# A change to a kernel

A Trainium2 kernel in raw Bass. Each change is traced through the code before it is run; then its result is given, and at the end why.

## The inputs

From the reference program:

~~~python
kernel_name = 'mk_gps_d2_gnn_r32_fb1e00'
~~~

The reference program's inputs, by name, type and shape:

~~~text
x: float32 [625, 512]
src: int32 [10000]
dst: int32 [10000]
L0_gnn_t0: float32 [1]
L0_gnn_mw1_0: float32 [512, 1024]
L0_gnn_mb1_0: float32 [1024]
L0_gnn_mlg_0: float32 [1024]
L0_gnn_mlb_0: float32 [1024]
L0_gnn_mw2_0: float32 [1024, 512]
L0_gnn_mb2_0: float32 [512]
L0_gnn_t1: float32 [1]
L0_gnn_mw1_1: float32 [512, 1024]
L0_gnn_mb1_1: float32 [1024]
L0_gnn_mlg_1: float32 [1024]
L0_gnn_mlb_1: float32 [1024]
L0_gnn_mw2_1: float32 [1024, 512]
L0_gnn_mb2_1: float32 [512]
L0_gnn_t2: float32 [1]
L0_gnn_mw1_2: float32 [512, 1024]
L0_gnn_mb1_2: float32 [1024]
L0_gnn_mlg_2: float32 [1024]
L0_gnn_mlb_2: float32 [1024]
L0_gnn_mw2_2: float32 [1024, 512]
L0_gnn_mb2_2: float32 [512]
L0_gnn_lng_1: float32 [512]
L0_gnn_lnb_1: float32 [512]
L0_gnn_lng_2: float32 [512]
L0_gnn_lnb_2: float32 [512]
L0_gnn_cw: float32 [1536, 512]
L0_gnn_cb: float32 [512]
L0_mix_qkv_w: float32 [512, 1536]
L0_mix_qkv_b: float32 [1536]
L0_mix_ln_g: float32 [512]
L0_mix_ln_b: float32 [512]
L0_mix_out_w: float32 [512, 512]
L0_mix_out_b: float32 [512]
L0_ffn_Wg: float32 [512, 8]
L0_ffn_W1: float32 [8, 512, 64]
L0_ffn_b1: float32 [8, 64]
L0_ffn_W2: float32 [8, 64, 512]
L0_ffn_b2: float32 [8, 512]
L1_gnn_W_e: float32 [8, 512, 64]
L1_gnn_W_r: float32 [8, 512, 64]
L1_gnn_a: float32 [8, 320]
L1_mix_W_qkv: float32 [1536, 512]
L1_mix_b_qkv: float32 [1536]
L1_mix_W_out: float32 [512, 512]
L1_mix_b_out: float32 [512]
L1_ffn_Wg: float32 [512, 8]
L1_ffn_bg: float32 [8]
L1_ffn_W1: float32 [8, 512, 64]
L1_ffn_b1: float32 [8, 64]
L1_ffn_W2: float32 [8, 64, 512]
L1_ffn_b2: float32 [8, 512]
L1_ffn_Ws1: float32 [512, 64]
L1_ffn_bs1: float32 [64]
L1_ffn_Ws2: float32 [64, 512]
L1_ffn_bs2: float32 [512]
~~~

## The kernel

This version passes the check below. Parts that the changes do not touch are left out, as marked.

~~~python
from contextlib import ExitStack
import concourse.bass as bass
from concourse import mybir
F32 = mybir.dt.float32
F16 = mybir.dt.float16
F32R = mybir.dt.float32r
I32 = mybir.dt.int32
U32 = mybir.dt.uint32
ALU = mybir.AluOpType
ACT = mybir.ActivationFunctionType
AX_X = mybir.AxisListType.X
RMAX = bass.bass_isa.ReduceOp.max
N, E, D = 625, 10000, 512
P = 125
NT = N // P
# ... lines 16 to 19 left out
H, HD = 8, 64
# ... lines 21 to 42 left out
WIDE = 96
WP = D + WIDE
HW = 4 * WIDE
# ... lines 46 to 52 left out
    at, out = 0, {}
# ... lines 54 to 70 left out
def psum_jobs():
# ... lines 72 to 96 left out
    for g in range(NT * H + LAG):
        if g < NT * H:
            jobs += [(("pair", g // H, g % H), "dve")]
        if g >= LAG:
            i, h = divmod(g - LAG, H)
# ... lines 102 to 113 left out
class PsumRing:
    SLOTS = 4
    def __init__(self, psum, filled, emptied):
        self.psum, self.filled_sem, self.emptied_sem = psum, filled, emptied
        self.place, self.nth, count = {}, [], {"act": 0, "dve": 0}
        self.at, self.before, last = [], [], {}
        for k, (name, who) in enumerate(psum_jobs()):
# ... lines 121 to 123 left out
            if name[0] == "pair":
# ... lines 125 to 135 left out
        before = self.before[self.place[name]]
# ... lines 137 to 147 left out
    def wait_emptied(self, eng, name):
        who, n = self.nth[self.place[name]]
        eng.wait_ge(self.emptied_sem[who], n)
# ... lines 151 to 157 left out
    def wait(self, n=None):
        self.eng.wait_ge(self.sem, self.n if n is None else n)
def build_gps(nc, a, out):
    with ExitStack() as ctx:
# ... lines 162 to 164 left out
        for at, end, name in ((0, 13824, None), (13824, 18944, "ex_low"), (18944, 29184, None),
                              (29184, 34304, "high_0"), (34304, 39424, "high_1"),
                              (39424, ARENA, None)):
# ... lines 168 to 172 left out
        def sig(name):
            if name not in signals:
                signals[name] = ctx.enter_context(nc.semaphore(name))
            return signals[name]
        ps = ctx.enter_context(nc.psum_tensor("ps", [128, 4096], F32))
        ring = PsumRing([ps[:, 1024 * s:1024 * (s + 1)] for s in range(4)], sig("psum_filled"),
                        {"act": sig("scalar_emptied"), "dve": sig("vector_emptied")})
# ... lines 180 to 185 left out
        ident = sb("ident", [128, 128])
# ... lines 187 to 237 left out
        high_0, high_1, low = (
# ... lines 239 to 241 left out
        ex_low, exm_low = low[:, 0], low[:, 1]
# ... lines 243 to 283 left out
        hea = view(11144, NT * H * (HD + 1) + WIDE - HD - 1, parts=P)
        hrx = view(36800, NT * H * HX, parts=P).rearrange("p (i h e) -> p i h e", i=NT, h=H)
        hr_high, hr_low = low[:, 0], low[:, 1]
# ... lines 287 to 315 left out
        S = view(34300, SCORED, N, parts=P)
# ... lines 317 to 344 left out
        smax = small[0:P, 744:744 + 24].rearrange("p (k h) -> p k h", h=H)
# ... lines 346 to 356 left out
        def _(sp):
# ... lines 358 to 436 left out
            for i in range(NT):
                if i == 2:
                    ring.wait_emptied(sp, ("y1", NT - 1))
                if i >= 3:
                    ring.wait_emptied(sp, ("pair", i - 3, H - 1))
# ... lines 442 to 459 left out
        def _(pool):
# ... lines 461 to 465 left out
            st.did(pool.memset(ident[:, :], 0.0))
            st.wait()
            pool.affine_select(out=ident[:, :], in_=ident[:, :], compare_op=ALU.not_equal, fill=1.0,
# ... lines 469 to 495 left out
            for i in range(NT):
                pool.wait_ge(sig("xn_ready"), i + 1)
                st.did(pool.tensor_scalar(exm[:, i, :], xn[:, i, :], 0.0, 1e-7, ALU.max, ALU.add))
                st.wait()
                pool.tensor_scalar(ex[:, i, :], exm[:, i, :], tcol[0:P, 0:1], None, ALU.mult)\
                    .then_inc(sig("messages_ready"), 1)
            largest_exponent(0)
            for i in range(NT):
                pool.wait_ge(sig("ex_ready"), i + 1)
                pool.tensor_tensor(exm[:, i, :], exm[:, i, :], ex[:, i, :], ALU.mult)\
                    .then_inc(sig("exm_ready"), 1)
                pool.wait_ge(sig("exm_ready"), i + 1)
                pool.tensor_tensor(ex_low[:, i, :], ex[:, i, :], high[0][:, 0, i, :].bitcast(F32),
                                   ALU.subtract).then_inc(sig("ex_low_ready"), 1)
            leave_exm_low(0)
            for i in range(NT):
                pool.wait_ge(sig("square_sums"), i + 1)
                pool.tensor_tensor(rn[:, 2 * H * i:2 * H * (i + 1)],
                                   nrm2[:, 2 * H * i:2 * H * (i + 1)],
                                   minus_half[:, 0:1].to_broadcast([P, 2 * H]),
                                   ALU.pow).then_inc(sig("rnorm_ready"), 1)
                pool.wait_ge(sig("k_abs"), i + 1)
                st.did(pool.tensor_tensor(k3[:, i, :], k3[:, i, :], qk[:, i, D:], ALU.mult))
                st.wait()
                pool.tensor_tensor(k3[:, i, :], k3[:, i, :], qk[:, i, D:], ALU.mult)\
                    .then_inc(sig("k_cubed"), 1)
            rsqrt_ln(NT)
            for l in range(LAYERS):
                lagged(lambda i: rsqrt_ln(), lambda i: None, lambda i: rsqrt_ln() if l else None)
                if l + 1 < LAYERS:
                    largest_exponent(l + 1)
                    leave_exm_low(l + 1)
            rsqrt_ln(2 * NT)
            pool.iota(edge_iota32, pattern=[[1, N]], base=0, channel_multiplier=0,
                      allow_small_or_imprecise_dtypes=True).then_inc(sig("edge_iota_ready"), 1)
            for i in range(NT):
                pool.wait_ge(sig("hr_high_ready"), i + 1)
                pool.tensor_tensor(hr_low[:, i, :].rearrange("p (h e) -> p h e", h=H),
                                   hrx[:, i, :, 0:HD],
                                   hr_high[:, i, :].bitcast(F32)
                                   .rearrange("p (h e) -> p h e", h=H),
                                   ALU.subtract).then_inc(sig("hr_low_ready"), 1)
            pool.wait_ge(sig("table_stored"), 32 * NT)
            pool.wait_ge(sig("pairs_filled"), 16 * 2 * (NP // 128))
            def gather(g):
                for rows, ends in ((gs, srci), (gd, dsti)):
                    pool.indirect_dma_start(
                        out=rows[:, g % GATHERS, :], out_offset=None, in_=table,
                        in_offset=bass.IndirectOffsetOnAxis(ap=ends[:, 2 * g:2 * g + 1], axis=0)
                    ).then_inc(sig(f"gathered_{g % GATHERS}"), 16)
            def scatter(g, n):
                t = 2 * g + n
                pool.wait_ge(sig("product_scored" if n else "gather_scored"), g + 1)
                if g:
                    pool.wait_ge(sig(f"scattered_{n}"), 16 * g)
                pool.indirect_dma_start(
                    out=pairs[n], out_offset=bass.IndirectOffsetOnAxis(
                        ap=pairi[:, t:t + 1], axis=0),
                    in_=sc[:, t % SCORES, :], in_offset=None
                ).then_inc(sig(f"scattered_{n}"), 16)
            pool.wait_ge(sig("tmp_free"), 1)
            pool.wait_ge(sig("spare_loaded"), 32)
            for g in range(GATHERS):
                gather(g)
            for g in range(TURNS):
                scatter(g, 0)
# ... lines 562 to 575 stand in the diff
                    pool.wait_ge(sig("pair_exp"), g + 1)
                    if (g + 1) // H + 1 < NT:
                        pool.wait_ge(sig("merged"), H + g + 2)
                    elif g + 1 < NT * H:
                        pool.wait_ge(sig("bias_ready"), g + 2)
                    Sg = S[:, g % SCORED, :]
                    pool.tensor_tensor(Sg, Sg, counts[:, i, 0:N].bitcast(F32),
                                       ALU.mult).then_inc(sig("pair_weighted"), 1)
                j, left = divmod(g - LAG - SUM_LAG - STATS_LAG, H)
                if 0 <= j < NT and left == H - 1:
                    rsqrt_ln()
                j, h = divmod(g - LAG - SUM_LAG, H)
                if 0 <= j < NT and h % 4 == 3:
                    b = h // 4
                    pool.wait_ge(sig("sums_used"), 2 * j + b + 1)
# ... lines 591 to 598 stand in the diff
            def turn(name, src_of, widths, at_of=None):
                slot = ring.claim(pe, name)
                for k, n in enumerate(widths):
                    at = at_of(k)
                    src = src_of(k)
                    rows = src.shape[0]
                    last = pe.transpose(slot[0:n, at:at + rows], src, ident[0:rows, 0:rows])
                ring.filled(last)
            def product(slot, m, lhsT_of, rhs_of, ks, n, extra=None):
                for lo in range(0, n, 512):
                    hi = min(lo + 512, n)
                    for k in range(ks):
                        last = mm(slot[0:m, lo:hi], lhsT_of(k), rhs_of(k)[:, lo:hi],
                                  start=(k == 0), stop=(k == ks - 1))
                return last
            def halves_product(slot, m, lhsT_of, rhs_of, ks, n):
                at, cut = across_banks(n).start, n // 2
                for lo, hi in ((0, cut), (cut, n)):
                    for k in range(ks):
                        last = mm(slot[0:m, at + lo:at + hi], lhsT_of(k), rhs_of(k)[:, lo:hi],
                                  start=(k == 0), stop=(k == ks - 1))
                return last
            def nodes(t, i):
                return lambda k: t[:, k, P * i:P * (i + 1)]
            pe.wait_ge(sig("zeros_ready"), 1)
            for n, (lo, hi) in enumerate(CHUNKS):
                if n:
                    pe.wait_ge(sig("raw_copied"), n)
                for i in range(NT):
                    mm(ps[0:P, 512 * i:512 * i + HALF], iota16z[:, 0:P], iota16z[:, 0:HALF],
                       start=True, stop=False, skip_group_check=True)
                with pe.Fori(lo, hi) as it:
                    for k in range(ONE_HOTS):
                        pe.wait_ge(sig("one_hots_ready"),
                                   it * (3 * ONE_HOTS // 2) + k + 1 + k // 2 + 1)
                        if k % 2:
                            pe.wait_ge(sig("scalar_hots_ready"),
                                       it * (ONE_HOTS // 2) + (k + 1) // 2)
                        for i in range(NT):
                            last = mm(ps[0:P, 512 * i:512 * i + HALF],
                                      one_hot[:, k, 0, P * i:P * (i + 1)],
                                      one_hot[:, k, 1, 0:HALF], start=False, stop=False,
                                      skip_group_check=True)
                        last.then_inc(sig("one_hots_used"), 1)
            pe.wait_ge(sig("raw_copied"), len(CHUNKS))
            def turn_xn(n, tiles=range(NT)):
                for i in tiles:
                    pe.wait_ge(sig("xn_ready"), NT * n + i + 1)
                    turn(("xnT", n, i), lambda k: xn[:, i, 128 * k:128 * (k + 1)], [128] * KC,
                         four_to_bank)
            pe.wait_ge(sig("ident_ready"), 1)
            turn_xn(0)
            pe.wait_ge(sig("mix0_loaded"), 48)
            for i in range(NT):
                ring.wait_emptied(pe, ("xnT", 0, i))
                slot = ring.claim(pe, ("qk", i))
                ring.filled(product(slot, P, nodes(xnT, i), lambda k: wqkv[:, k, :], KC, 2 * D))
            for i in range(NT):
                slot = ring.claim(pe, ("v", i))
                ring.filled(product(slot, P, nodes(xnT, i), lambda k: wqkv[:, k, 2 * D:], KC, D))
            def head_at(h):
                return 512 * (h // 4) + WIDE * (h % 4)
            def mix0():
                pe.wait_ge(sig("kf_ready"), NT)
                pe.wait_ge(sig("va_ones"), 2)
                slot = ring.claim(pe, ("kv",))
                for h in range(H):
                    at = head_at(h)
                    for i in range(NT):
                        v0 = (HD + 1) * (H * i + h)
                        last = mm(slot[:, at:at + WIDE], kf[:, i, 128 * h:128 * (h + 1)],
                                  va[:, v0:v0 + WIDE], start=(i == 0), stop=(i == NT - 1),
                                  skip_group_check=True)
# ... lines 672 to 676 left out
                def attend(i):
# ... lines 678 to 680 left out
                    for h in range(H):
                        at = head_at(h)
                        last = mm(slot[0:P, at:at + WIDE], qfT[:, i % 2, P * h:P * (h + 1)],
                                  kv[:, (HD + 1) * h:(HD + 1) * h + WIDE], start=True, stop=True,
                                  skip_group_check=True)
# ... lines 686 to 696 left out
            for l in range(LAYERS):
# ... lines 698 to 701 left out
                for j in range(KC):
                    for n, (name, low) in enumerate((("den", ex_low), ("num", exm_low))):
                        slot = ring.claim(pe, (name, l, j))
                        for b in range(2):
                            for part in (high[l][:, n], low):
                                for i in range(NT):
                                    last = mm(slot[:, 512 * b:512 * b + HALF],
                                              part[:, i, 128 * j:128 * (j + 1)],
                                              counts[:, i, HALF * b:HALF * (b + 1)],
                                              start=(part is not low and i == 0),
                                              stop=(part is low and i == NT - 1))
# ... lines 713 to 717 left out
                def widen(i):
                    slot = ring.claim(pe, ("u", l, i))
                    for k in range(KC):
                        if i == 0:
                            pe.wait_ge(sig("hT_ready"), KC * l + k + 1)
                        for lo in range(0, HID, 512):
                            last = mm(slot[0:P, lo:lo + 512], nodes(hT, i)(k),
# ... lines 725 to 760 left out
            def out_f0(i):
                slot = ring.claim(pe, ("f0o", i))
                ring.wait_emptied(pe, ("f0T", i))
                for k in range(KC):
                    mm(slot[0:P, 0:D], fT[:, i % 2, P * k:P * (k + 1)], f0w2[:, k, :],
                       start=(k == 0), stop=False)
                ring.filled(mm(slot[0:P, 0:D], twos[:, :], f0b2, start=False, stop=True))
# ... lines 768 to 774 left out
            def edge_turn(e):
# ... lines 776 to 778 left out
                for i in range(NT):
                    last = mm(turned[0:P, 128 * i:128 * i + P],
# ... lines 781 to 783 left out
            def edge_product(e):
# ... lines 785 to 788 left out
                for part in (hr_high, hr_low):
                    for i in range(NT):
                        last = mm(product_at[0:P, at:at + D], hotsT[e % 2][:, i, :],
# ... lines 792 to 805 left out
            def context():
                slot = ring.claim(pe, ("ctx",))
                ring.wait_emptied(pe, ("kn", KC - 1))
                ring.wait_emptied(pe, ("v1", NT - 1))
                for j in range(KC):
                    for i in range(NT):
                        last = mm(slot[:, 128 * j:128 * (j + 1)], kn[:, i, 128 * j:128 * (j + 1)],
                                  v1[:, i, 128 * j:128 * (j + 1)], start=(i == 0),
                                  stop=(i == NT - 1), skip_group_check=True)
                ring.filled(last)
            def attended(j):
                ring.wait_emptied(pe, ("ctx",))
                slot = ring.claim(pe, ("oT", j))
                ring.filled(halves_product(slot, 128, lambda k: ctxb[:, j, :],
                                           lambda k: qT[:, j, :], 1, N))
            def mix1_project(i):
                ring.wait_emptied(pe, ("oT", KC - 1))
                pe.wait_ge(sig("wo1_loaded"), 32)
                slot = ring.claim(pe, ("y1", i))
                ring.filled(product(slot, P, nodes(oT, i), lambda k: wo1[:, k, :], KC, D))
            ring.wait_emptied(pe, ("hre", NT - 1))
            pe.wait_ge(sig("hrx_ready"), NT)
            edge_turn(0)
            pe.wait_ge(sig("hr_low_ready"), NT)
            pe.wait_ge(sig("mix1_loaded"), 32)
            for e in range(PROJECTED[-1] + 1):
                if e + 1 < TURNS:
                    edge_turn(e + 1)
                if e < TURNS:
                    edge_product(e)
                if e in KEYS:
                    key_or_query("kT", D, KEYS.index(e))
                if e in QUERIES:
                    key_or_query("qT", 0, QUERIES.index(e))
                if e in VALUES:
                    value(VALUES.index(e))
                if e in KEYS_TURNED:
                    key_turned(KEYS_TURNED.index(e))
                if e == CONTEXT:
                    context()
                if e in ATTENDED:
                    attended(ATTENDED.index(e))
                if e in ROWS_TURNED:
                    h = ROWS_TURNED.index(e)
                    turn(("rT", h), lambda k: hrx[:, k, h, :], [HX] * NT, lambda k: 128 * k)
                if e in PROJECTED:
                    mix1_project(PROJECTED.index(e))
            pe.wait_ge(sig("gather_scored"), TURNS)
            pe.wait_ge(sig("product_scored"), TURNS)
            ring.wait_emptied(pe, ("rT", H - 1))
            sums = ring.psum[3]
            for g in range(NT * H + LAG + TURNED_LAG):
                i, h = divmod(g, H)
                if i < NT:
                    slot = ring.claim(pe, ("pair", i, h))
                    ring.filled(halves_product(slot, P, lambda k: lhsx[:, h, P * i:P * (i + 1)],
                                               lambda k: rhsx[:, h, :], 1, N))
                i, h = divmod(g - LAG, H)
                if 0 <= i < NT:
                    pe.wait_ge(sig("pair_weighted"), i * H + h + 1)
                    turn(("exT", i, h), lambda k: S[:, (g - LAG) % SCORED, P * k:P * (k + 1)], [P] * NT,
                         lambda k: 128 * k)
                i, h = divmod(g - LAG - TURNED_LAG, H)
                if 0 <= i < NT:
# ... lines 870 to 876 stand in the diff
                                  exTh[:, (i * H + h) % TURNED, P * k:P * (k + 1)],
                                  hea[:, v0:v0 + WIDE], start=(k == 0), stop=(k == NT - 1),
                                  skip_group_check=True)
                    last.then_inc(sig("head_summed"), 1)
            pe.wait_ge(sig("sums_used"), 2 * NT)
            turn_xn(3)
            pe.wait_ge(sig("f1_loaded"), 64)
            for i in range(NT):
                slot = ring.claim(pe, ("f1", i))
                ring.wait_emptied(pe, ("xnT", 3, i))
                ring.filled(halves_product(slot, P, nodes(xnT, i), lambda k: f1w[:, k, :], KC, WP))
            KX = HD + H + 1
            def turn_f1(i):
                pe.wait_ge(sig("g1_ready"), i + 1)
                turn(("f1T", i), lambda k: g1[:, i, 128 * k:min(128 * (k + 1), WX + 1)],
                     [128] * KC + [KX], four_to_bank)
            def out_f1(i):
                slot = ring.claim(pe, ("f1o", i))
                ring.wait_emptied(pe, ("f1T", i))
                for k in range(KC):
                    mm(slot[0:P, 0:D], g1T[:, i % 2, P * k:P * (k + 1)], f1w2[:, k, :],
                       start=(k == 0), stop=False)
                ring.filled(mm(slot[0:P, 0:D], g1T[0:KX, i % 2, 512:512 + P], f1w3,
                               start=False, stop=True))
            lagged(turn_f1, out_f1)
        @block.scalar
        def _(act):
            st = Steps(act, sig("scalar_step"))
            def copy(dst, src):
                return act.activation(dst, src, ACT.Copy)
            def empty_turned(name, dst, n, k=KC):
                slot = ring.wait_filled(act, name)
                ring.emptied(copy(dst, slot[0:128, 0:k * P].rearrange("p (k n) -> p k n", k=k)),
                             name)
            def xn_turned(n):
                for i in range(NT):
                    empty_turned(("xnT", n, i), xnT[:, :, P * i:P * (i + 1)], P)
            def one_hots(it, k):
                static = isinstance(it, int) and it == 0
                t = slice(k, k + 1) if static else bass.ds(it * ONE_HOTS + k, 1)
                if not static:
                    act.wait_ge(sig("one_hots_used"), it * ONE_HOTS + (k + 1 - ONE_HOTS))
                act.activation(far[:, k // 2, 0:HALF], iota16[:, 0:HALF], ACT.Abs,
                               bias=neg_dstm[:, t]).then_inc(sig("far_ready"), 1)
                act.wait_ge(sig("far_ready"), it * (ONE_HOTS // 2) + (k + 1) // 2)
                act.activation(one_hot[:, k, 1, 0:HALF], far[:, k // 2, 0:HALF], ACT.Relu,
                               scale=neg_dstw[:, t], bias=dstw[:, t])\
                    .then_inc(sig("scalar_hots_ready"), 1)
            def one_hot_turns(lo, hi):
                with act.Fori(lo, hi) as it:
                    for k in range(1, ONE_HOTS, 2):
                        one_hots(it, k)
            def exponentials(l, tiles=range(NT)):
                act.wait_ge(sig("zneg_ready"), l + 1)
                for i in tiles:
                    act.activation(high[l][:, 0, i, :], ex[:, i, :], ACT.Exp,
                                   bias=zneg[0:P, :]).then_inc(sig("ex_high"), 1)
                    act.wait_ge(sig("ex_high"), NT * l + i + 1)
                    act.activation(ex[:, i, :], ex[:, i, :], ACT.Exp, bias=zneg[0:P, :])\
                       .then_inc(sig("ex_ready"), 1)
            def high_of_exm(l):
                for i in range(NT):
                    act.wait_ge(sig("exm_ready"), NT * l + i + 1)
                    act.activation(high[l][:, 1, i, :], exm[:, i, :], ACT.Copy)\
                       .then_inc(sig("exm_high"), 1)
            def copy_counts(n):
                act.wait_ge(sig("one_hots_used"), CHUNKS[n][1] * ONE_HOTS)
                if n:
                    act.wait_ge(sig("unpacked"), n)
                act.activation(raw, ps[0:P, 0:512 * NT].rearrange("p (i n) -> p i n", i=NT)
                               [:, :, 0:HALF], ACT.Copy).then_inc(sig("raw_copied"), 1)
# ... lines 948 to 1055 left out
                slot = ring.wait_filled(act, ("hre", i))
                act.activation(hrx[:, i, :, 0:HD],
                               slot[0:P, D:2 * D].rearrange("p (h e) -> p h e", h=H), ACT.Copy)\
                   .then_inc(sig("hr_copied"), 1)
                act.activation(hr_high[:, i, :], slot[0:P, D:2 * D], ACT.Copy)\
                   .then_inc(sig("hr_high_ready"), 1)
            def edge_turned(e):
                act.wait_ge(sig("edge_turned"), e + 1)
                if e >= 2:
                    act.wait_ge(sig("edge_product"), e - 1)
                act.activation(hotsT[e % 2], ring.psum[2][0:P, 0:128 * NT]
                               .rearrange("p (i n) -> p i n", i=NT)[:, :, 0:P], ACT.Copy)\
                   .then_inc(sig("hotsT_ready"), 1)
            def kq_turned(name, dst, bias, j):
                slot = ring.wait_filled(act, (name, j))
                ring.emptied(act.activation(dst[:, j, :], slot[:, across_banks(N)], ACT.Identity,
                                            bias=col(bias, j)), (name, j))
            def k_exponential(j):
                act.wait_ge(sig("kmax_ready"), j + 1)
                act.activation(ek[:, j, :], ek[:, j, :], ACT.Exp, bias=kmax[:, j:j + 1],
                               accum_out=ksum[:, j:j + 1]).then_inc(sig("ek_ready"), 1)
            def k_natural(j):
                ring.wait_emptied(act, ("v1", NT - 1))
                slot = ring.wait_filled(act, ("kn", j))
                ring.emptied(copy(kn[:, :, 128 * j:128 * (j + 1)],
                                  slot[0:P, 0:NT * 128].rearrange("p (i c) -> p i c", i=NT)),
                             ("kn", j))
            def out_turned(j):
                slot = ring.wait_filled(act, ("oT", j))
                ring.emptied(copy(oT[:, j, :], slot[:, across_banks(N)]), ("oT", j))
            def rows_turned(h):
                if h == 0:
                    act.wait_ge(sig("rhsx_terms"), 1)
                slot = ring.wait_filled(act, ("rT", h))
                rows = slot[0:HX, 0:128 * NT].rearrange("p (i n) -> p i n", i=NT)[:, :, 0:P]
                act.activation(rhsx[:, h, :].rearrange("p (i n) -> p i n", i=NT), rows,
                               ACT.Identity, scale=not_last, bias=ident[0:HX, HX - 1:HX])
                ring.emptied(act.activation(lhsx[:, h, :].rearrange("p (i n) -> p i n", i=NT),
                                            rows, ACT.Identity, scale=prdx_of(0, h),
                                            bias=prdx_of(1, h)), ("rT", h))
            for e in range(TURNS + 1):
                if e < TURNS:
                    edge_turned(e)
                if e - 1 in KEYS:
                    kq_turned("kT", ek, "k_b", KEYS.index(e - 1))
                if e - 1 in QUERIES:
                    kq_turned("qT", qT, "q_b", QUERIES.index(e - 1))
                if e - 3 in KEYS:
                    k_exponential(KEYS.index(e - 3))
                if e - 1 in KEYS_TURNED:
                    k_natural(KEYS_TURNED.index(e - 1))
                if e - 1 in ATTENDED:
                    out_turned(ATTENDED.index(e - 1))
                if e - 1 in ROWS_TURNED:
                    rows_turned(ROWS_TURNED.index(e - 1))
            for g in range(NT * H + LAG + SUM_LAG):
                if LAG <= g < NT * H + LAG:
                    i, h = divmod(g - LAG, H)
                    slot = ring.wait_filled(act, ("exT", i, h))
                    if g - LAG >= TURNED:
                        act.wait_ge(sig("head_summed"), g - LAG - TURNED + 1)
                    ring.emptied(copy(exTh[:, (g - LAG) % TURNED, :].rearrange("p (k n) -> p k n", k=NT),
                                      slot[0:P, 0:NT * 128].rearrange("p (k n) -> p k n", k=NT)
                                      [:, :, 0:P]), ("exT", i, h))
# ... lines 1120 to 1126 stand in the diff
                j, h = divmod(g - LAG - SUM_LAG, H)
                if 0 <= j < NT and h % 4 == 3:
                    b = h // 4
                    act.wait_ge(sig("sums_inverted"), 2 * j + b + 1)
                    if j:
                        act.wait_ge(sig("heads_added"), 2 * (j - 1) + b + 1)
                    for n in range(4):
                        at = 512 * b + WIDE * n
                        last = act.activation(otmp[:, HD * (4 * b + n):HD * (4 * b + n + 1)],
                                              ring.psum[3][0:P, at:at + HD], ACT.Copy,
                                              scale=rden[:, 4 * b + n:4 * b + n + 1])
                    last.then_inc(sig("sums_used"), 1)
            xn_turned(3)
            for i in range(NT):
                for n, (lo, hi) in enumerate(GATES):
                    if i == (0, 1)[n]:
                        act.wait_ge(sig("f1_gap"), n + 1)
                        act.activation(p12[:, 0, lo:hi], p12[:, 1, lo:hi], ACT.Exp)\
                            .then_inc(sig("f1_exp"), 1)
                if i >= 2:
                    ring.wait_filled(act, ("f1o", i - 2))
                slot = ring.wait_filled(act, ("f1T", i))
                copy(g1T[:, i % 2, 0:KC * P], slot[:, 0:KC * P])
                ring.emptied(copy(g1T[0:HD + H + 1, i % 2, 512:512 + P],
                                  slot[0:HD + H + 1, 512:512 + P]), ("f1T", i))
        @block.vector
        def _(v):
            st = Steps(v, sig("vector_step"))
            TT, TS, STT = v.tensor_tensor, v.tensor_scalar, v.scalar_tensor_tensor
            lns, lns_done = [0], [0]
            def ln_stats(parts):
                i = lns[0] % NT
                lns[0] += 1
                for n, part in enumerate(parts):
                    st.did(v.bn_stats(stat[:, 12 * i + 6 * n:12 * i + 6 * (n + 1)], part))
                st.wait()
                st.did(v.bn_aggr(mv[:, i, :], stat[:, 12 * i:12 * i + 6 * len(parts)]))
                st.wait()
                TS(mv[:, i, 1:2], mv[:, i, 1:2], LN_EPS, None, ALU.add)\
                    .then_inc(sig("variance_ready"), 1)
            def ln_apply(dst, src):
                i = lns_done[0] % NT
                lns_done[0] += 1
                v.wait_ge(sig("rstd_ready"), lns_done[0])
                return TS(dst, src, mv[:, i, 0:1], rstd[:, i:i + 1], ALU.subtract, ALU.mult)
            def stats_of_x(i):
                ln_stats([x[:, i, :]])
            def normed_x(i):
                ln_apply(xn[:, i, :], x[:, i, :]).then_inc(sig("xn_ready"), 1)
            st.did(v.memset(iota16z[:, :], 0.0))
            st.wait()
            v.memset(zmax, -3e38).then_inc(sig("zeros_ready"), 1)
            v.wait_ge(sig("edges_loaded"), 32)
            st.did(v.tensor_copy(srcf, srci[0:P, :]))
            st.did(v.tensor_copy(dstf, dsti[0:P, :]))
            v.wait_ge(sig("pool_step"), 1)
            st.did(v.tensor_copy(iota16, iotai))
            st.wait()
            st.did(STT(out=pairf, in0=srcf, scalar=float(N), in1=dstf, op0=ALU.mult, op1=ALU.add))
            st.wait()
            v.wait_ge(sig("spare_rows"), 1)
            st.did(v.tensor_copy(pairi[0:P, :], pairf))
            st.did(TS(above, dstf, float(HALF), None, ALU.is_ge))
            st.wait()
            st.did(STT(out=dstm, in0=above, scalar=-float(HALF), in1=dstf, op0=ALU.mult,
                       op1=ALU.add))
            st.did(TS(dstw, above, PACK - 1, 1.0, ALU.mult, ALU.add))
            st.wait()
            TS(neg_dstm, dstm, -1.0, None, ALU.mult).then_inc(sig("hot_terms_ready"), 1)
            TS(neg_dstw, dstw, -1.0, None, ALU.mult).then_inc(sig("hot_terms_ready"), 1)
            def one_hots(k, t):
                TS(one_hot[:, k, 0, :], iota16, srcf[:, t], None, ALU.is_equal)\
                    .then_inc(sig("one_hots_ready"), 1)
                if k % 2 == 0:
                    TS(one_hot[:, k, 1, 0:HALF], iota16[:, 0:HALF], dstm[:, t], dstw[:, t],
                       ALU.is_equal, ALU.mult).then_inc(sig("one_hots_ready"), 1)
# ... lines 1203 to 1209 left out
            def messages(l, i):
                st.did(TS(exm[:, i, :], (xl if l else xn)[:, i, :], 0.0, 1e-7, ALU.max, ALU.add))
                st.wait()
                st.did(TS(ex[:, i, :], exm[:, i, :], tcol[0:P, l:l + 1], None, ALU.mult))
                st.wait()
                st.did(v.reduce_max(zt[:, i:i + 1], ex[:, i, :], AX_X))
            def largest_exponent(l):
# ... lines 1217 to 1219 left out
                TS(zneg, zall, -1.0, HEADROOM, ALU.mult, ALU.add).then_inc(sig("zneg_ready"), 1)
            def weigh(l, i):
                v.wait_ge(sig("ex_ready"), NT * l + i + 1)
                TT(exm[:, i, :], exm[:, i, :], ex[:, i, :], ALU.mult).then_inc(sig("exm_ready"), 1)
# ... lines 1224 to 1227 left out
            def unpack(n):
                v.wait_ge(sig("raw_copied"), n + 1)
                st.did(TS(upper, raw, 1 / PACK, (1 - PACK / 2) / PACK, ALU.mult, ALU.add))
# ... lines 1231 to 1233 left out
                st.did(STT(out=raw, in0=upper, scalar=-PACK, in1=raw, op0=ALU.mult, op1=ALU.add))
# ... lines 1235 to 1263 left out
            def heads(slot, parts=P):
                return slot[0:parts, :].rearrange("p (b n) -> p b n", b=2)[:, :, 0:HW]\
# ... lines 1266 to 1291 left out
            def scaled(s, name):
                for i in range(NT):
                    TT(th[:, i, D * s:D * (s + 1)].rearrange("p (g e) -> p g e", e=HD),
                       qk[:, i, D * s:D * (s + 1)].rearrange("p (g e) -> p g e", e=HD),
                       rn[:, 16 * i + H * s:16 * i + H * (s + 1)].unsqueeze(2)
                       .to_broadcast([P, H, HD]), ALU.mult).then_inc(sig(name), 1)
# ... lines 1298 to 1300 left out
            TT(tn, nrm2, rn, ALU.mult).then_inc(sig("norms_ready"), 1)
# ... lines 1302 to 1305 left out
            def aggregate(l, j):
# ... lines 1307 to 1311 left out
                if KC * l + j >= 2:
                    ring.wait_emptied(v, ("num", *divmod(KC * l + j - 2, KC)))
# ... lines 1314 to 1318 left out
                ring.emptied(TT(r2, r2, halves(slot), ALU.mult), ("num", l, j))
# ... lines 1320 to 1324 left out
            st.did(TS(pw, pw, 1.5, 0.75, ALU.mult, ALU.add))
            def feature(f, m, i):
# ... lines 1327 to 1329 left out
                return TT(o, o, b, ALU.mult)
# ... lines 1331 to 1337 left out
            ring.emptied(TS(kv[:, 0:H * (HD + 1)].rearrange("p (b h e) -> p b h e", b=2, h=4),
                            heads(slot, 128), 1.0 / N, None, ALU.mult), ("kv",))
            st.wait()
            for i in range(NT):
                v.wait_ge(sig("q_logs"), i + 1)
                TT(q2[:, i, :].rearrange("p (h e) -> p h e", h=H),
                   q2[:, i, :].rearrange("p (h e) -> p h e", h=H),
                   pw[:, i, :].unsqueeze(2).to_broadcast([P, H, HD]),
                   ALU.mult).then_inc(sig("q_powers"), 1)
# ... lines 1347 to 1350 left out
            def divide_heads(dst, slot, eps):
# ... lines 1352 to 1357 left out
                return TT(dst.rearrange("p (b h e) -> p b h e", b=2, h=4), s[:, :, :, 0:HD],
                          r.unsqueeze(3).to_broadcast([P, 2, 4, HD]), ALU.mult)
# ... lines 1360 to 1371 left out
            for l in range(LAYERS):
# ... lines 1373 to 1379 left out
                for i in range(NT + 2):
# ... lines 1381 to 1399 left out
                    if j >= 0:
                        if l:
                            st.did(ln_apply(y, y))
                            st.wait()
                            st.did(TT(y, y, lngr, ALU.mult))
# ... lines 1405 to 1407 left out
                            STT(out=xl[:, j, :], in0=y, scalar=0.0, in1=xl[:, j, :],
# ... lines 1409 to 1443 left out
            def two_weights(gap, exp, n):
# ... lines 1445 to 1453 left out
                st.did(TT(p12[:, 0, t], p12[:, 0, t], p12[:, 2, t], ALU.mult))
                st.wait()
            def fg_in(i):
                ring.wait_emptied(v, ("f0", i))
                for n, t in ((2, fg1), (0, fg2)):
                    STT(out=t[:, i, :], in0=fh[:, i, :], scalar=p12[:, n, i:i + 1],
                        in1=f0b1r, op0=ALU.mult, op1=ALU.add).then_inc(sig("f0_in"), 1)
# ... lines 1461 to 1485 left out
            flat = hea[:, 0:NT * H * (HD + 1)]
            hea4 = flat.rearrange("p (i h e) -> p i h e", i=NT, h=H)
            st.did(v.memset(flat.rearrange("p (g e) -> p g e", e=HD + 1)[:, :, HD:HD + 1], 1.0))
            st.did(v.memset(hea[:, NT * H * (HD + 1):], 0.0))
            st.did(TT(ar[:, 3, :], ar[:, 3, :], ar[:, 0, :], ALU.subtract))
            st.wait()
            st.did(TS(ar[:, 0, :], ar[:, 0, :], 2.0, None, ALU.mult))
            st.wait()
            for i in range(NT):
# ... lines 1495 to 1501 left out
                for n, t in ((2, he_i), (1, he_i), (3, hr_i)):
                    st.did(TT(tmp[:, n - 1, :].rearrange("p (h e) -> p h e", h=H), t,
                              ar[:, n, :].rearrange("p (h e) -> p h e", h=H), ALU.mult))
# ... lines 1505 to 1516 left out
            for n in range(2):
                st.did(v.tensor_copy(prdx[HD:HX, n, :],
                                     ident[HD:HX, HX - 1 - n:HX - n].to_broadcast([2, H])))
            TS(not_last, ident[0:HX, HX - 1:HX], -1.0, 1.0, ALU.mult, ALU.add)\
# ... lines 1521 to 1526 left out
            st.did(TS(minus_ident, ident[0:P, 0:P], -1.0, None, ALU.mult))
# ... lines 1528 to 1536 left out
            def context():
# ... lines 1538 to 1542 left out
                for j in range(KC):
                    for g in range(2):
                        r = slice(HD * g, HD * (g + 1))
                        last = TS(ctxb[r, j, HD * g:HD * (g + 1)],
                                  slot[r, 128 * j + HD * g:128 * j + HD * (g + 1)],
                                  krec[r, j:j + 1], None, ALU.mult)
# ... lines 1549 to 1555 left out
            def one_hots_of_edges(e):
# ... lines 1557 to 1562 left out
                STT(out=edge_hots[e % 2][:, 1, :], in0=edge_iota, scalar=edge_srcf[:, t],
                    in1=edge_hots[e % 2][:, 0, :], op0=ALU.is_equal, op1=ALU.subtract)\
                    .then_inc(sig("edge_hots_ready"), 1)
            def weighted_rise(dst, src, name):
                STT(out=dst, in0=src, scalar=0.0, in1=ar[:, 0, :], op0=ALU.max,
                    op1=ALU.mult).then_inc(sig(name), 1)
            def score(src, g, n):
                t = 2 * g + n
                if t >= SCORES:
                    v.wait_ge(sig(f"scattered_{n}"), 16 * ((t - SCORES) // 2 + 1))
                v.tensor_reduce(sc[0:P, t % SCORES, :], src.rearrange("p (h e) -> p h e", h=H),
                                AX_X, ALU.add)\
                    .then_inc(sig("product_scored" if n else "gather_scored"), 1)
            one_hots_of_edges(0)
            one_hots_of_edges(1)
            for g in range(TURNS):
                k, dif = g % GATHERS, difs[g % 2]
                if g + 2 < TURNS:
                    one_hots_of_edges(g + 2)
                if g >= 2:
                    v.wait_ge(sig("product_scored"), g - 1)
                v.wait_ge(sig("edge_product"), g + 1)
                weighted_rise(dif, ring.psum[3][0:P, 512 * (g % 2):512 * (g % 2) + D],
                              "product_weighted")
                v.wait_ge(sig(f"gathered_{k}"), 32 * (g // GATHERS + 1))
                TT(gd[0:P, k, :], gd[0:P, k, :], gs[0:P, k, :], ALU.subtract)\
                    .then_inc(sig("differences"), 1)
                v.wait_ge(sig("product_weighted"), g + 1)
                score(dif, g, 1)
                v.wait_ge(sig("differences"), g + 1)
                weighted_rise(gd[0:P, k, :], gd[0:P, k, :], "gather_weighted")
                v.wait_ge(sig("gather_weighted"), g + 1)
                score(gd[0:P, k, :], g, 0)
                if g - 2 in KEYS:
                    k_largest(KEYS.index(g - 2))
                if g - 1 in VALUES:
                    values(VALUES.index(g - 1))
                if g - 1 == CONTEXT:
                    context()
                if g - 1 in PROJECTED:
                    mix1_out(PROJECTED.index(g - 1))
            def prdx_of(n, h):
                at = KC * (h % 2) + h // 2
                return prdx[0:HX, n, at:at + 1]
            for i, turn in enumerate(PROJECTED):
                if turn >= TURNS - 1:
                    mix1_out(i)
            def merge(i, k):
                if k == 0:
                    v.wait_ge(sig(f"pairs_loaded_{i % 3}"), 16 * (i // 3 + 1))
                if k % 4 == 0:
                    v.wait_ge(sig(f"stage_loaded_{k // 4}"), 16 * (i + 1))
                part = slice(N * k, N * (k + 1))
                TT(pt[i % 3][0:P, part], pt[i % 3][0:P, part], stage[0:P, part],
                   ALU.max).then_inc(sig("merged"), 1)
            for k in range(H):
                merge(0, k)
            for g in range(NT * H + LAG + SUM_LAG + NORM_LAG):
                i, h = divmod(g, H)
                if i < NT:
                    if h == 0:
                        v.wait_ge(sig("merged"), H * (i + 1))
                    p3 = pt[i % 3][0:P, :].rearrange("p (d h) -> p d h", h=H)
                    Sg = S[:, g % SCORED, :]
                    if g >= SCORED:
                        ring.wait_filled(v, ("exT", *divmod(g - SCORED, H)))
                    slot = ring.wait_filled(v, ("pair", i, h))
                    ring.emptied(v.tensor_tensor_reduce(
# ... lines 1631 to 1636 stand in the diff
                        merge(i + 1, h)
                j, h = divmod(g - LAG - SUM_LAG, H)
                if 0 <= j < NT and h % 4 == 3:
                    b = h // 4
                    v.wait_ge(sig("head_summed"), j * H + h + 1)
                    s4 = ring.psum[3][0:P, 512 * b:512 * b + HW]\
                        .rearrange("p (h e) -> p h e", h=4)
                    r = rden[:, 4 * b:4 * (b + 1)]
                    if j:
                        v.wait_ge(sig("sums_used"), 2 * (j - 1) + b + 1)
                    st.did(TS(r, s4[:, :, HD], 1e-16, None, ALU.add))
                    st.wait()
                    v.reciprocal(r, r).then_inc(sig("sums_inverted"), 1)
                j, left = divmod(g - LAG - SUM_LAG - STATS_LAG, H)
                if 0 <= j < NT and left == H - 1:
                    v.wait_ge(sig("heads_added"), 2 * (j + 1))
                    stats_of_x(j)
                j, left = divmod(g - LAG - SUM_LAG - NORM_LAG, H)
                if 0 <= j < NT and left == H - 1:
                    normed_x(j)
            v.wait_ge(sig("f1_loaded"), 64)
            def f1_in(i):
                slot = ring.wait_filled(v, ("f1", i))
                at = across_banks(WP).start
                ring.emptied(TT(g1[:, i, 0:WX], slot[0:P, at:at + WX], f1r, ALU.add), ("f1", i))
                ring.wait_emptied(v, ("f1", i))
                st.did(v.tensor_copy(lg8[:, i, :], g1[:, i, WX - H:WX]))
                st.wait()
                st.did(v.max(top8[:, i, :], lg8[:, i, :]))
                st.wait()
                st.did(v.max_index(idx8[:, i, :], top8[:, i, :], lg8[:, i, :]))
                st.wait()
                st.did(v.tensor_copy(idf8[:, i, :], idx8[:, i, :]))
            def g1_of(i):
                comb = g1[:, i, WX - H:WX]
                st.did(TS(comb, io8, idf8[:, i, 1:2], p12[:, 0, i:i + 1], ALU.is_equal, ALU.mult))
                st.did(TS(lg8[:, i, :], io8, idf8[:, i, 0:1], p12[:, 2, i:i + 1],
                          ALU.is_equal, ALU.mult))
                st.wait()
                st.did(TT(comb, comb, lg8[:, i, :], ALU.add))
                st.did(TS(g1[:, i, D:D + HD], g1[:, i, D:D + HD], 0.0, 0.5, ALU.max, ALU.mult))
                st.did(v.memset(g1[:, i, WX:WX + 1], 0.5))
                st.wait()
                h3 = g1[:, i, 0:D].rearrange("p (h e) -> p h e", h=H)
                STT(out=h3, in0=h3, scalar=0.0, in1=comb.unsqueeze(2).to_broadcast([P, H, HD]),
                    op0=ALU.max, op1=ALU.mult).then_inc(sig("g1_ready"), 1)
            for i in range(NT - 1):
                f1_in(i)
            two_weights("f1_gap", "f1_exp", 0)
            g1_of(0)
            g1_of(1)
            f1_in(NT - 1)
            two_weights("f1_gap", "f1_exp", 1)
            for i in range(2, NT):
                g1_of(i)
            for i in range(NT):
                add_to_x(("f1o", i), i)
def lay_out(i):
    import numpy as np
    heads = i["L1_gnn_a"].reshape(H, 5, HD).transpose(1, 0, 2).reshape(5, H * HD)
    vec = {f"mb1_{l}": i[f"L0_gnn_mb1_{l}"] for l in range(LAYERS)}
    vec |= {f"mb2_{l}": i[f"L0_gnn_mb2_{l}"] for l in range(LAYERS)}
    vec |= {f"{n}_{l}": i[f"L0_gnn_{n}_{l}"] for l in (1, 2) for n in ("lng", "lnb")}
    vec |= {"qkv_b": i["L0_mix_qkv_b"], "out_b": i["L0_mix_out_b"], "cb": i["L0_gnn_cb"],
# ... lines 1701 to 1741 left out
~~~

## The check

Each version is built for the chip and then run in the instruction-level simulator with its race detector on. The run must end, and the outputs must be finite and agree with the reference within bounds. A version can fail by a data race, a semaphore race, a deadlock, NaN or inf, wrong values, a read of memory that it has not written, or a refusal by the build. The simulator fills memory that was never written with NaN and refuses most reads of bytes that still belong to an earlier tile.

## Change 1, to the kernel above

~~~diff
--- before.py
+++ after.py
@@ -562,14 +562,6 @@
                 if g + GATHERS < TURNS:
                     gather(g + GATHERS)
                 scatter(g, 1)
-            def least_bias(g):
-                i, h = divmod(g, H)
-                ring.wait_emptied(pool, ("pair", i, h))
-                low = smax[:, 0, h:h + 1]
-                pool.tensor_scalar(smax[:, 1, h:h + 1], low, 0.2, low, ALU.mult, ALU.min)\
-                    .then_inc(sig("least_ready"), 1)
-            for g in range(2):
-                least_bias(g)
             for g in range(NT * H + LAG + SUM_LAG + STATS_LAG):
                 i, h = divmod(g, H)
                 if i < NT:
@@ -591,8 +583,6 @@
                     half = slice(256 * b, 256 * (b + 1))
                     pool.tensor_tensor(x[:, j, half], x[:, j, half], otmp[:, half], ALU.add)\
                         .then_inc(sig("heads_added"), 1)
-                if g + 2 < NT * H:
-                    least_bias(g + 2)
         @block.tensor
         def _(pe):
             mm = pe.matmul
@@ -870,7 +860,9 @@
                     ring.wait_emptied(pe, ("exT", i, h))
                     if i and h % 4 == 0:
                         pe.wait_ge(sig("sums_used"), 2 * i - 1 + h // 4)
-                    at = head_at(h)
+                    at, spare = head_at(h), 512 * (h // 4) + HW
+                    mm(sums[0:P, spare:spare + 128], ident[0:P, 0:P], hea[:, 0:128], start=True,
+                       stop=True, skip_group_check=True)
                     for k in range(NT):
                         v0 = (HD + 1) * (H * k + h)
                         last = mm(sums[0:P, at:at + WIDE],
@@ -1120,7 +1112,6 @@
                 i, h = divmod(g, H)
                 if i < NT:
                     act.wait_ge(sig("bias_ready"), g + 1)
-                    act.wait_ge(sig("least_ready"), g + 1)
                     Sg = S[:, g % SCORED, :]
                     act.activation(Sg, Sg, ACT.Exp, scale=-1.0,
                                    bias=smax[:, 1, h:h + 1]).then_inc(sig("pair_exp"), 1)
@@ -1631,6 +1622,9 @@
                         Sg, slot[0:P, across_banks(N)], p3[:, :, h], -1.0, 3e38, ALU.add,
                         ALU.min, smax[:, 0, h:h + 1]), ("pair", i, h))
                     ring.wait_emptied(v, ("pair", i, h))
+                    low = smax[:, 0, h:h + 1]
+                    STT(out=smax[:, 1, h:h + 1], in0=low, scalar=0.2, in1=low, op0=ALU.mult,
+                        op1=ALU.min)
                     STT(out=Sg, in0=Sg, scalar=0.2, in1=Sg, op0=ALU.mult, op1=ALU.min)\
                         .then_inc(sig("bias_ready"), 1)
                     if i + 1 < NT:
~~~

### Trace

1. The diff, hunk by hunk.
   - Pool, first hunk: `least_bias` and its calls for g = 0 and 1 go. It read `smax[:, 0, h]`, wrote `smax[:, 1, h]` and incremented `least_ready`.
   - Pool, second hunk: the call `least_bias(g + 2)` goes.
   - Tensor: before each head's five matmuls, one matmul writes `sums[0:P, spare:spare + 128]` with `spare = 512 * (h // 4) + HW`. It reads `ident[0:P, 0:P]` and `hea[:, 0:128]`, has `start=True, stop=True`, and increments nothing.
   - Scalar: `act.wait_ge(sig("least_ready"), g + 1)` goes.
   - Vector: after `ring.wait_emptied(v, ("pair", i, h))`, an STT writes `smax[:, 1, h:h + 1]` without an increment, ahead of the STT on `Sg` that increments `bias_ready`.

2. Semaphore counts. `least_ready` had 2 + 38 = 40 increments and a scalar wait for g + 1 up to 40. Both sides are removed, and no other printed line names it. The remaining counts (`bias_ready`, `pair_exp`, `pair_weighted`, `head_summed`, `sums_used`) keep one increment per old increment. Vector gains no wait, so no new cycle is formed.

3. Does the new STT read `smax[:, 0, h]` too early? The Trainium skill's VectorE page warns that DRAIN does not protect a same-engine read after write. Here `tensor_tensor_reduce` writes both `Sg` and the minimum and increments through `ring.emptied`, and `ring.wait_emptied(v, ("pair", i, h))` stands before the new STT. For g = 0, 17 and 39 the wait names that same pair. The removed pool code relied on the same completion. This read is ordered.

4. Does scalar see `smax[:, 1, h]`? It waits `bias_ready` for g + 1, which is incremented by the following STT on `Sg`. That increment must imply that the `[125, 1]` STT is finished. The Trainium skill's PSUM page states that the ScalarE, VectorE and GpSimdE queues are strict FIFO. The existing `context` on vector signals only its last TS, and `rows_turned` on scalar signals only the second of two activations, `rhsx` then `lhsx`. The new pair has the same form. The second STT neither reads nor writes `smax`, so no dependency between the two needs a wait.

5. Can vector overwrite a bias that scalar still reads? Column h is rewritten after H = 8 turns: h = 0 at g = 0, 8, 16, 24, 32. Formerly pool wrote g + 2 only after `pair_exp` had reached g + 1. That protection went with the block. Two paths remain:
   - Vector at g waits `("exT", g - SCORED)` filled. That transpose waited for `pair_weighted`, which waited for `pair_exp`. It covers column reuse if SCORED is at most 8.
   - Vector waits `("pair", i, h)` filled. Tensor issues pair g after the transpose of g - 1 - LAG, which waited for `pair_weighted` g - LAG. At g = 8 with LAG at most 7, exp 0 is complete; at g = 39 the same covers exp 31.

   The values of LAG and SCORED are left out. `S` starts at 34300 with 625 columns per slot, so eight slots end at 39300, and a failure needs both LAG of 8 or more and SCORED of 9 or more. The printed lines do not show the race.

6. Legality and aliasing of the new STT. Its inputs and output are `[125, 1]` in SBUF at partition 0, with a constant scalar, mult and min. Output column 752 + h differs from input 744 + h. The same form is already used on `Sg`. Python scope: `low` becomes local to the vector function; no printed line of that function reads an outer bare `low`. The left-out lines are not judged.

7. Bounds of the new matmul. `HW` = 4 * 96 = 384. For h = 0..3, spare = 384, columns 384..511; for h = 4..7, spare = 896, columns 896..1023. Each stays in one 2 KiB bank. Head columns are 0..95, 96..191, 192..287 and 288..383 of the bank, so there is no overlap. K = 125 on both operands, M = 125, N = 128.

8. Does `start=True` damage head sums? The Trainium skill's PSUM page says it clears the written bits of the whole bank on the quadrants touched, not the data. The new matmul comes before `k = 0` of head h, and head h - 1 has already issued its `k = 4`. No group is open. Head h then begins with its own `start=(k == 0)`, which clears the bits anyway, and its matmuls 1 to 4 accumulate on set bits. The values are unchanged.

9. Bank conflicts and write after read. The matmul stands after `sums_used` is awaited. For i = 1, h = 0 the wait is for 1: bank 0 of tile 0 was read. For i = 1, h = 4 it is for 2: bank 1. For i = 4, h = 4 it is for 8. `sums_used` comes from scalar after `sums_inverted`, hence after vector's TS read too. At h = 1, 2, 3 the readers of the bank have not begun, since vector waits `head_summed` for j * H + h + 1 with h = 3 or 7. While bank 0 is read, tensor is in bank 1.

10. First trip, i = 0: no `sums_used` wait, and columns 384..511 are new for this phase. Earlier readers were `weighted_rise` over 512 columns of `ring.psum[3]` per turn, from column `512 * (g % 2)`. Tensor waits for `product_scored` = TURNS, and each `score(dif, g, 1)` follows a wait on `product_weighted`. After the last trip, `sums_used` 2 * NT precedes `turn_xn(3)`, and the spare writes share tensor's in-order completion with `head_summed`. Both ends close.

11. Operands. `hea[:, 0:128]` spans heads 0 and 1 of node tile 0, below the filled 2600 columns; ones and padding are memset on vector. The first head's own matmuls read 0..95 of it, and head 1's read 65..160 next. Its per-tile fill is left out. `ident` is in use for `exT` transposes throughout. Could types differ? `ident` comes from `sb` without a type, `hea` and `S` from `view` without a type, and `S` is already paired with `ident`. So `hea` matches. The last read of columns 0..127 moves to head 39, where the ordinary reads of `hea` still run; what later reuses that memory is left out.

12. Forecast. The spare matmul is bounded, ordered and unread, and the bias keeps its value. The riskiest new access is vector's rewrite of `smax[:, 1, h]` eight turns later, closed by the wait on `("pair", i, h)` filled, with `exT` filled behind it, for any LAG up to 7. A race there would need unusually long lags. A pass is expected.

Verdict before the run: it passes the check (chance of passing: 87 in 100).

### Result

The version passed the check. It also gave the right result on a Trainium2 chip.

## Why change 1 passed

A near version failed with a data race:

~~~text
PsumBankConflict: PSUM bank conflict (core 0): DVE READ(ps) and the earlier PE WRITE(ps) both use PSUM bank 6, partitions 0-31, and nothing orders them: the earlier instruction is PE instruction #2652 and engine DVE is only synchronized with PE instructions through #2641.
Prior Instruction I-4290 :  PE Matmult out=[dt.float32@ps_set+3456:[[4096, 125], [1, 128]]] in=[dt.float32@arena_set+11144:[[40500, 125], [1, 128]], dt.float32@ident_set:[[128, 125], [1, 125]]] start_tensor_calc=True stop_tensor_calc=True tile_size=(128, 128) tile_position=(0, 0) 
[cut]
~~~

From that version to this one:

~~~diff
--- before.py
+++ after.py
@@ -861,5 +861,7 @@
                     if i and h % 4 == 0:
                         pe.wait_ge(sig("sums_used"), 2 * i - 1 + h // 4)
-                    at = head_at(h)
+                    at, spare = head_at(h), 512 * (h // 4) + HW
+                    mm(sums[0:P, spare:spare + 128], ident[0:P, 0:P], hea[:, 0:128], start=True,
+                       stop=True, skip_group_check=True)
                     for k in range(NT):
                         v0 = (HD + 1) * (H * k + h)
@@ -869,6 +871,4 @@
                                   skip_group_check=True)
                     last.then_inc(sig("head_summed"), 1)
-                    mm(sums[0:P, HW:HW + 128], ident[0:P, 0:P], hea[:, 0:128], start=True,
-                       stop=True, skip_group_check=True)
             pe.wait_ge(sig("sums_used"), 2 * NT)
             turn_xn(3)
~~~

The easiest break is the spare matmul, which writes the PSUM banks that vector reads through `s4` and scalar through `ring.psum[3]`. Three things in the code keep it right. It follows `pe.wait_ge(sig("sums_used"), 2 * i - 1 + h // 4)`. Its column `512 * (h // 4) + HW` stays in the head's own bank. It precedes the matmuls whose last one carries `last.then_inc(sig("head_summed"), 1)`, which vector awaits before reading.

The near version wrote `sums[0:P, HW:HW + 128]` after that increment, for every head. Column 3456 is 3072 + 384, in bank 6. After head 3's increment, PE therefore still wrote bank 6 while its readers could be at work. The message shows this: PE #2652 wrote `ps` at 3456, and DVE was synchronized only through #2641. The DVE line is not named; it is likely the `s4` read.

The deciding rule, from the Trainium skill's PSUM page, is that two engines must not access one bank and quadrant together, whatever the columns; the message agrees. `start=True` does no damage, since each head's group opens afresh at `k == 0`.

The bias move holds because vector waits for the pair's emptying before reading the minimum, and signals `bias_ready` on the next in-order STT.

The trace in hindsight. The forecast was right. Step 9 decided it, with step 7's bounds: own bank, after `sums_used`, before `head_summed`. Step 5 left the values of LAG and SCORED open, and the pass shows no race on the bias column for the values used. Step 4's example of `context` rested on a left-out line, since only `last = TS(` is printed and not its increment; `rows_turned` is printed in full. Step 11 left the per-tile fill of `hea` and the later reuse of its memory to unseen lines; the simulator found no fault there. Timing on the chip is settled only by the chip's own right result.

To carry over. When an unread matmul is added to a PSUM bank that other engines read, check its bank as well as its columns, and check that it falls after the readers' release and before the increment that lets them read.
